# A change to a kernel

A Trainium2 kernel in raw Bass. Each change is traced through the code before it is run; then its result is given, and at the end why.

## The inputs

From the reference program:

~~~python
kernel_name = 'mk_xattn_ffn_d1_seqx_r4_17b2b6'
~~~

The reference program's inputs, by name, type and shape:

~~~text
x: float32 [1, 2048, 256]
ctx_1024: float32 [1, 1601, 256]
L0_xattn_w1: float32 [256, 1024]
L0_xattn_b1: float32 [1024]
L0_xattn_w2: float32 [1024, 256]
L0_xattn_b2: float32 [256]
L0_xattn_g1: float32 [256]
L0_xattn_beta1: float32 [256]
L0_xattn_g2: float32 [256]
L0_xattn_beta2: float32 [256]
L0_xattn_g3: float32 [256]
L0_xattn_beta3: float32 [256]
L0_ffn_wg: float32 [8, 256]
L0_ffn_w1: float32 [8, 512, 256]
L0_ffn_w3: float32 [8, 512, 256]
L0_ffn_w2: float32 [8, 256, 512]
~~~

## The kernel

This version passes the check below. Parts that the changes do not touch are left out, as marked.

~~~python
import numpy as np
import concourse.bass as bass
from concourse import mybir
from contextlib import ExitStack
F32, F16, U32, I32 = mybir.dt.float32, mybir.dt.float16, mybir.dt.uint32, mybir.dt.int32
ALU = mybir.AluOpType
ACT = mybir.ActivationFunctionType
X = mybir.AxisListType.X
P = 128
S, D = 2048, 256
L = 1601
DFF = 1024
NE, NI = 8, 512
TOP = 2
NT = S // P
KD = D // P
NZ = -(-L // P)
ZR = L - (NZ - 1) * P
KF = DFF // P
KI = NI // P
CH = 4 * P
TB = 4
NB = NT // TB
def full_tiles(blocks):
    return -(-(blocks * TB * TOP * P - NE * (P - 1)) // P)
PHASES = ((NB - 2, 0, full_tiles(NB - 2)),
          (NB - 1, full_tiles(NB - 2), full_tiles(NB - 1)),
          (NB, full_tiles(NB - 1), (TOP * S + NE * (P - 1)) // P))
EPS = 1e-5
WS = 64.0
SM = float(D) ** -0.5
MASKED = -60000.0
GS = 1024.0
SELF_SHIFT = -6.0
NP = KD * 2 + KI * D // CH
NJ = (TOP * S + NE * (P - 1)) // P
BL = NT
# ... lines 38 to 44 stand in the diff
def xattn_ffn_moe(nc, x, z, zT, w1, w2, wgT, we, b1, rows, out):
    with ExitStack() as ctx:
        def sb(name, shape, dt=F32):
            return ctx.enter_context(nc.sbuf_tensor(name, shape, dt))
        def sem(name):
            return ctx.enter_context(nc.semaphore(name))
        hrow = nc.dram_tensor("hrow", (S + SPARE * P, 2 * D), F16, kind="Internal").ap()
        ident = sb("ident", [P, P])
        ident16 = sb("ident16", [P, P], F16)
        mask = sb("mask", [P, P], F16)
        tri = sb("tri", [P, P], F16)
        ones = sb("ones", [P, P], F16)
        expo = sb("expo", [P, TB])
        bridge = sb("bridge", [P, 3])
        gap = sb("gap", [P, NJ])
        iota8 = sb("iota8", [P, NE])
        ebase = sb("ebase", [P, NE])
        cuts = sb("cuts", [P, NT])
        cutf = sb("cutf", [P, NT])
        tri8 = sb("tri8", [P, NE, NE])
        jot = sb("jot", [P, NJ])
# ... lines 66 to 72 left out
        arena = sb("arena", [P, NE * NP * 2 * CH], F16)
        ew = arena[:].rearrange("p (n a c) -> p n a c", a=2, c=CH)
        NA = NE * NP * 2 * CH
# ... lines 76 to 81 left out
        FREE0 = -(-NT * (DV + D) // (2 * CH))
        FREE1 = z0 // (2 * CH)
# ... lines 84 to 96 left out
        def row_cols(q, a, c):
            at, w = c * 2 * CH + a * (CH if c < 3 else P), CW[c]
            return prow[:, q, at:at + w]
        def prob_t(q, a, m, r):
            c, k = m // 4, m % 4
            at = q * 2 * NT * P + c * 2 * CH + a * (CH if c < 3 else P) + k * P
            return ph[:r, at:at + P]
        def ybT(u, a, k):
            if u == NB - 1 and a:
                return ph[:, 4096 + k * CH:4096 + (k + 1) * CH]
            return prow[:, k, ROW:ROW + CH] if a else ph[:, k * 2 * NT * P + ROW:k * 2 * NT * P + ROW + CH]
# ... lines 108 to 153 left out
        def q_row(t):
            return stage[:, t % 2, CH:PW].bitcast(F16)[:, :2 * D]
        def inside(buf, at, shape, dt=F32):
            n = int(np.prod(shape[1:]))
            v = buf[:].rearrange("p a b -> p (a b)")[:, at:at + n].bitcast(dt)
# ... lines 159 to 161 left out
        def route(j, at, shape, dt=F32):
            if j == 0:
                return inside(u, at, shape, dt)
            n = int(np.prod(shape[1:]))
            names = " ".join("abc"[:len(shape) - 1])
            return turned[:, at:at + n].bitcast(dt).rearrange(
# ... lines 168 to 178 left out
        def q_home(q, at, shape):
            v = stage[:, q, CH + at:CH + at + int(np.prod(shape[1:]))]
# ... lines 181 to 190 left out
        before = inside(qst, 7 * NJ, [P, NJ], U32)
# ... lines 192 to 206 left out
        def hot_rows(j):
            at = j * TB * TOP * P if j < NB - 1 else 5120
            return ph[:, at:at + TB * TOP * P].rearrange("p (k r) -> p k r", r=P)
# ... lines 210 to 218 left out
        ps = [ctx.enter_context(nc.psum_tensor(f"ps{n}", [P, CH], F32)) for n in range(8)]
        C_CH = -(-L // CH)
        CW = [CH] * (C_CH - 1) + [L - CH * (C_CH - 1)]
        psT = ps[4:6]
        psO = ps[6:8]
        psQ = ps[2:4]
        acc = ps[4:8]
        p16 = probT[:, 1].rearrange("p a t c -> p (a t c)").rearrange("p (s a c) -> p s a c", s=4, a=2)
        names = """vec_in b1_in x_pair x_in0 x_in1 x_in2 x_in3 consts fill_made z_in0 z_in1 z_in2 z_in3 stage_in0 stage_in1 st_hi st_lo
# ... lines 228 to 233 left out
            m_stat m_agg m_var m_rstd m_h m_hhi m_hlo h_t h_tr h_cp h_half r_logit r_lg r_rk r_used r_dl r_exp r_val r_cho r_rank r_run
            h_out x1_out fill_out r_count r_tab r_next r_made r_listed r_list chain links_p
            e_x0 e_x1 e_x2 e_x3 e_a0 e_a1 e_a2 e_a3 e_xtr e_xcp e_up e_sil e_act e_ahi e_alo e_down e_y
# ... lines 237 to 254 left out
        for k in range(KD):
            for a in range(0, DFF, CH):
                pieces.append((w1[k * P:(k + 1) * P, a:a + CH], wide(CH), w1s[:, 0, k, a:a + CH],
                               w1s[:, 1, k, a:a + CH], WS))
# ... lines 259 to 262 left out
        def expert_piece(n):
            return (we[n, :, :] if isinstance(n, int) else we[bass.ds(n, 1), :, :].rearrange("a p c -> p (a c)"),
                    wide(CH), ew[:, n, 0, :], ew[:, n, 1, :], WS)
# ... lines 266 to 273 left out
        def wait(eng, name, n):
            eng.wait_ge(sm[name], n)
# ... lines 276 to 299 left out
        def step_from(i):
            return sum(STEP_PIECES[:i]) + sum(len(CHUNK_PIECES[u]) for t, u in FIRST.items() if t < i)
# ... lines 302 to 306 left out
        def split_chunk(fn, eng, u, f):
            for n, at in enumerate(CHUNK_PIECES[u]):
                if at == f:
                    split_cross(fn, eng, chunk_from(u) + n)
        G_FF = N_SELF + len(cross)
        in_zT = -(-(z0 + 2 * NZ * D) // (2 * CH))
# ... lines 313 to 321 left out
        def rest_place(m):
            n = PLACE_OF[m % PLACES]
            if n < 4:
                return prob[:, 0, n * CH:(n + 1) * CH], f"z_in{n}", 16 * (N_SELF // SLOTS + m // PLACES + 1)
            if n < 6:
                q = (G_FF + n) % 2
                return stage[:, q, :CH], f"stage_in{q}", 16 * ((G_FF - N_SELF + 1 - q) // 2 + 1)
            return prob[:, 1, (n - 6) * CH:(n - 5) * CH], f"x_in{n - 6}", 32
# ... lines 330 to 367 left out
        NG = len(GROUPS)
        LAG = 2
        LAST_OF = [max(n for n, (j, _) in enumerate(GROUPS) if j == b) for b in range(NB)]
        def width_of(parts):
            return sum((TB - t0) * P for _, t0, _ in parts)
        L0_TRANS = {2: 1, 5: 2, 12: 3}
        L0_STATS = {2: 2, 9: 3}
        L0_NORM = {3: 2, 10: 3}
        L0_LOS = {2: 1, 5: 2, 12: 3}
        L0_VLO = {2: 1, 6: 2, 13: 3}
        S_ROWS = {LAST_OF[j] + LAG: j for j in range(NB - 1)}
        S_NORM = {LAST_OF[j] + LAG + 2: j for j in range(NB - 1)}
        FILL_AT = 8
        Q_AT = LAST_OF[2] + 3
        C_EARLY_AT = NG - 3
        SELF_PIECES = {7: 1}
        SELF_PIECES.update({s: 1 + s % 2 for s in range(14, 22)})
        SELF_PIECES.update({s: 2 - s % 2 for s in range(25, 33)})
        SELF_PIECES.update({s: 1 for s in range(33, NG)})
        assert sum(SELF_PIECES.values()) == N_SELF
# ... lines 388 to 395 stand in the diff
            return ps[2 - 2 * k] if u == NB - 1 else psT[k]
        def pv_sum(i):
            return ps[3][:, D:2 * D] if i == NT - 1 else psO[i % 2][:, :D]
        def q_cols(t):
# ... lines 400 to 421 stand in the diff
        def x_bank(n):
            if n < 2:
                return ps[2 - 2 * n][:, D:].bitcast(F16)
            return psT[n % 2][:, D:].bitcast(F16)
        block = ctx.enter_context(nc.Block())
        def store_x1(sp, j, tiles):
            wait(sp, "n_x1", j + 1)
            for n in tiles:
                sp.dma_start(out[n * P:(n + 1) * P, :], y[:, n, :]).then_inc(sm["x1_out"], 16)
        def h_turn(sp, j):
            wait(sp, "m_hlo", j + 1)
            for n in range(2):
                sp.dma_start_transpose(hT[:, 2 * n:2 * n + 2].rearrange("p m a k c -> p (m a k) c"),
                                       hs[:, 2 * n:2 * n + 2].rearrange("p m a d -> p (m a d)")
                                       ).then_inc(sm["h_t"], 16)
        def store_h(sp, j):
            wait(sp, "m_hlo", j + 1)
            sp.dma_start(hrow[j * TB * P:(j + 1) * TB * P, :].rearrange("(m p) c -> p m c", p=P),
                         hs.rearrange("p m a d -> p m (a d)")).then_inc(sm["h_out"], 16)
        @block.sync
        def _(sp):
# ... lines 443 to 487 left out
            for i in range(NT - 1):
# ... lines 489 to 509 left out
                for j, at in enumerate(FIRST_OUT):
                    if i in (at, at + 1):
                        store_x1(sp, j, range(j * TB + 2 * (i - at), j * TB + 2 * (i - at) + 2))
            def act_turn(n):
# ... lines 514 to 516 left out
                wait(sp, "e_alo", n + 1)
# ... lines 518 to 524 left out
            for n in range(NJ):
# ... lines 526 to 529 left out
                if n == H_AT:
# ... lines 531 to 534 left out
        def _(pool):
# ... lines 536 to 633 left out
            def rstd_of(pre, j):
                wait(pool, pre + "var", j + 1)
                g.tensor_tensor(rstd4[:], veps4[:], expo[:], ALU.pow).then_inc(sm[pre + "rstd"], 1)
            def out_scaled(j):
                rstd_of("n_", j)
# ... lines 639 to 673 left out
            def h_norm(j):
                rstd_of("m_", j)
# ... lines 676 to 708 left out
            rstd_of("n_", 2)
# ... lines 710 to 713 left out
            def gather(n):
# ... lines 715 to 719 left out
                wait(pool, "r_list", p + 1)
# ... lines 721 to 739 left out
                    if n % RING != 1:
                        pool.wait_ge(sm[f"e_add{(n - 2) % RING}"], done)
                    g.tensor_tensor(gap[:, n:n + 1], expo[:, 0:1], expo[:, 0:1], ALU.mult)
                wait(pool, "e_y", n + 1)
                g.indirect_dma_start(out[:rows_of(p), :], bass.IndirectOffsetOnAxis(ridx[:, n:n + 1], 0),
                                     ys[:, n % RING, :], None, compute_op=ALU.add
                                     ).then_inc(sm[f"e_add{n % RING}"], 16)
            gather(0)
            gather(1)
            out_adds(2)
            rstd_of("m_", 2)
            gather(2)
            gather(3)
            gather(4)
            rstd_of("n_", NB - 1)
            gather(5)
            gates(2)
            weigh(2)
            issued = 6
            for n in range(NJ):
                for _ in range(MOST):
# ... lines 761 to 770 stand in the diff
            add(NJ - 1)
        @block.scalar
        def _(act_):
            a = nc.scalar
            def copy(o, i):
                return a.activation(o, i, ACT.Copy)
            def l0_his(b):
                for k in range(KD):
                    wait(act_, "l0_tr", KD * b + k + 1)
                    copy(yT[:, 0, k, b * TB:(b + 1) * TB, :],
                         ps[2 + k][:].rearrange("p (m t) -> p m t", m=TB)).then_inc(sm["l0_hi"], 1)
                copy(yvh[:, b * TB:(b + 1) * TB, :D], y[:, b * TB:(b + 1) * TB, :]).then_inc(sm["l0_vhi"], 1)
            def c_exps(t, c):
                q, w = t % 2, CW[c]
                act_.wait_ge(sm["c_bias"], t + 1)
                a.activation(row_cols(q, 0, c), ps[c][:, :w], ACT.Exp, bias=nbias[:, q, :], scale=SM)
                a.activation(ps[c][:, :w], ps[c][:, :w], ACT.Exp, bias=nbias[:, q, :], scale=SM,
                             accum_out=esum[:, q, c:c + 1]).then_inc(sm["c_exp"], 1)
            def q_hi(t):
                if t > 2:
# ... lines 791 to 797 left out
            def s_exps(s):
                w = width_of(GROUPS[s][1])
                wait(act_, "s_scores", s + 1)
                a.activation(p16[:, s % 4, 0, :w], ps[s % 2][:, :w], ACT.Exp, bias=shift[:], scale=SM).then_inc(sm["s_exp"], 1)
                a.activation(ps[s % 2][:, :w], ps[s % 2][:, :w], ACT.Exp, bias=shift[:], scale=SM).then_inc(sm["s_exp"], 1)
# ... lines 803 to 844 left out
            def h_hi(j):
                wait(act_, "m_h", TB * (j + 1))
                if j:
                    wait(act_, "h_out", 16 * j)
                copy(hs[:, :, 0, :], h4).then_inc(sm["m_hhi"], 1)
            def h_copy(j, n):
                wait(act_, "h_tr", 2 * (j - 2) + n + 1)
                copy(hT[:, 2 * n:2 * n + 2].rearrange("p m a k c -> p (m a k c)"),
                     h_bank(j, n)[:].bitcast(F16)).then_inc(sm["h_cp"], 1)
# ... lines 854 to 859 left out
            def ffn(u):
                for f in range(KF):
# ... lines 862 to 866 left out
                    if u == 1 and f == 2:
                        h_hi(0)
                    if u == NB - 1 and f == 6:
                        out_scaled(2)
                    if u > 1:
                        for m in REST_AT[u].get(f, ()):
# ... lines 873 to 884 left out
            h_hi(1)
# ... lines 886 to 894 left out
            def silu(n, q):
                act_.wait_ge(sm["e_up"], n + 1)
                a.activation(sil[:, q, :], ps[2 * q][:], ACT.Silu, scale=1.0 / WS).then_inc(sm["e_sil"], 1)
            def act_hi(n, s):
# ... lines 899 to 901 left out
                copy(arow[:, s, 0, :], ps[2 * (s % 2) + 1][:]).then_inc(sm["e_ahi"], 1)
            def e_step(n, s, nxt=True):
                silu(n, s % 2)
                if nxt:
                    x_copy(n + 1, 1 - s % 2)
                act_hi(n, s)
            def weighted(n, s):
                act_.wait_ge(sm["e_down"], n + 1)
                wait(act_, "r_list", [p for p in range(3) if n >= PHASES[p][1]][-1] + 1)
                if n < RING:
                    wait(act_, "x1_out", 16 * TB * (NB - 2))
                else:
                    act_.wait_ge(sm[f"e_add{s}"], 4 * (n - s))
                a.activation(ys[:, s, :], psO[s % 2][:, :D], ACT.Copy, scale=rgate[:, n:n + 1]).then_inc(sm["e_y"], 1)
            x_copy(0, 0)
            x_copy(1, 1)
            a.activation(shift[:], shift[:], ACT.Silu)
            silu(0, 0)
            h_hi(2)
            x_copy(2, 0)
            act_hi(0, 0)
            silu(1, 1)
            h_copy(2, 0)
            act_hi(1, 1)
            x_copy(3, 1)
            h_copy(2, 1)
            for n in range(2, E_LOOP):
# ... lines 929 to 941 stand in the diff
            copy(actT[:, (NJ - 1) % RING, 0].rearrange("p k c -> p (k c)"),
                 last_bank(0)).then_inc(sm["e_lcp"], 1)
        @block.tensor
        def _(pe):
            t = nc.tensor
            def mm3(o, lhs, rhs, first, last):
                for n, (a, b) in enumerate(PARTS):
                    r = t.matmul(o, lhs(a), rhs(b), start=first and n == 0, stop=last and n == 2)
                return r
            def l0_trans(b):
                if b:
                    wait(pe, "l0_lo", KD * b)
                for m in range(TB):
                    wait(pe, "l0_nrm", TB * b + m + 1)
                    for k in range(KD):
                        r = t.transpose(ps[2 + k][:, m * P:(m + 1) * P], y[:, b * TB + m, k * P:(k + 1) * P], ident[:])
                        if m == TB - 1:
                            r.then_inc(sm["l0_tr"], 1)
            def q_trans(t):
                wait(pe, "s_y", t // TB + 1)
# ... lines 962 to 968 left out
            def c_scores(t_, cs, first=False):
# ... lines 970 to 974 left out
                for c in cs:
# ... lines 976 to 988 left out
                    for k in range(KD):
                        r = mm3(ps[c][:, :w], lambda a: qT[:, q, a, k, :],
                                lambda b: zTs[:, b, k, c * CH:c * CH + w], k == 0, k == KD - 1)
# ... lines 992 to 995 left out
            def first_scores():
                for n, (k, a, b) in enumerate(((0, 0, 0), (1, 0, 0), (0, 0, 1), (0, 1, 0), (1, 0, 1), (1, 1, 0))):
# ... lines 998 to 1001 left out
                    t.matmul(ps[0][:], yT[:, a, k, 0, :], yT[:, b, k, 0:TB, :], start=n == 0, stop=False)
                t.matmul(ps[0][:, :P], ident16[:], mask[:], start=False, stop=True).then_inc(sm["s_scores"], 1)
            def s_scores(s):
# ... lines 1005 to 1008 left out
                for n, (kt, t0, at) in enumerate(parts):
                    o = ps[s % 2][:, at:at + (TB - t0) * P]
# ... lines 1011 to 1014 left out
                    if diag:
                        r = t.matmul(ps[s % 2][:, at:at + P], ident16[:], mask[:], start=False, stop=True)
                r.then_inc(sm["s_scores"], 1)
            def s_pv(s):
                j, parts = GROUPS[s]
                wait(pe, "s_lo", s + 1)
                for kt, t0, at in parts:
                    wait(pe, "l0_vlo", kt // TB + 1)
                    for m in range(t0, TB):
# ... lines 1024 to 1027 left out
                        hi = p16[:, s % 4, 0, at + (m - t0) * P:at + (m - t0 + 1) * P]
                        lo = p16[:, s % 4, 1, at + (m - t0) * P:at + (m - t0 + 1) * P]
# ... lines 1030 to 1060 left out
            def c_pv(i):
# ... lines 1062 to 1066 left out
                else:
                    pe.wait_ge(sm["c_lo"], C_CH * NT)
                    wait(pe, "r_lg", 2)
# ... lines 1070 to 1109 left out
            def down(u, f):
# ... lines 1111 to 1118 left out
                for m in range(TB):
                    r = mm3(ps[4 + m][:, :D], lambda a: hidT[:, a, g % 4, m * P:(m + 1) * P],
# ... lines 1121 to 1125 left out
            def h_trans(j, half):
                wait(pe, "m_hlo", j + 1)
                if j < NB - 1:
                    pe.wait_ge(sm["c_lo"], C_CH * NT)
                for m in range(2):
                    for a in range(2):
                        for k in range(KD):
                            c = (m * 2 * KD + a * KD + k) * P
                            r = t.transpose(h_bank(j, half)[:].bitcast(F16)[:, c:c + P],
                                            hs[:, 2 * half + m, a, k * P:(k + 1) * P], ident16[:])
                r.then_inc(sm["h_tr"], 1)
            def logits(j):
                if j < 2:
                    wait(pe, "h_t", 32 * (j + 1))
                    pe.wait_ge(sm["c_lo"], C_CH * (AFTER_OF[j + 1] + 2))
                else:
                    wait(pe, "h_cp", min(2 * (j - 1), 3))
                if j == NB - 1:
                    wait(pe, "h_half", 1)
                for m in range(TB):
                    for k in range(KD):
                        r = mm3(lg_cols(j)[:, m * NE:(m + 1) * NE], lambda a: hT[:, m, a, k, :],
                                lambda b: wgs[:, b, k, :], k == 0, k == KD - 1)
                r.then_inc(sm["r_logit"], 1)
            def ranks(j):
                wait(pe, "consts", 25)
                wait(pe, "r_cho", j + 1)
                if j:
                    wait(pe, "r_run", j)
                for m in range(TB):
                    n = j * TB + m
                    o = rk_cols(j)[:, m * NE:(m + 1) * NE]
                    r = t.matmul(o, tri[:], cho[:, n, :], start=True, stop=n == 0)
                    for b in range(m):
                        r = t.matmul(o, ones[:], cho[:, j * TB + b, :], start=False, stop=j == 0 and b == m - 1)
                    if j:
                        r = t.matmul(o, ones[:], run[:, j - 1, :], start=False, stop=True)
                r.then_inc(sm["r_rank"], 1)
            def counts(p):
                wait(pe, "r_run", PHASES[p][0])
                t.matmul(count_cols(p), ones[:], run[:, PHASES[p][0] - 1, :], start=True,
                         stop=True).then_inc(sm["r_count"], 1)
            def make_lists(p):
                wait(pe, "r_made", p + 1)
                n = TB * TOP
                for k in range(pairs_of(p)):
                    r = t.matmul(list_cols(p), hot_rows(k // n)[:, k % n, :],
                                 spread(p)[:, k].rearrange("p a n -> p (a n)"),
                                 start=k == 0, stop=k == pairs_of(p) - 1)
                r.then_inc(sm["r_listed"], 1)
            for i in range(NT - 2):
# ... lines 1177 to 1194 left out
                if u:
                    logits(u - 1)
# ... lines 1197 to 1203 left out
                if u:
                    ranks(u - 1)
# ... lines 1206 to 1214 left out
            logits(1)
# ... lines 1216 to 1221 left out
            ranks(1)
            counts(0)
# ... lines 1224 to 1250 left out
            def e_ups(n, q):
                at = expert[n]
                pe.wait_ge(sm["e_xcp"], n + 1)
                if not (isinstance(n, int) and n < 2):
                    pe.wait_ge(sm["e_alo"], n - 1)
                for h in range(2):
                    for k in range(KD):
                        r = mm3(ps[2 * q + h][:], lambda a: xT[:, q, a * KD + k, :],
                                lambda b: ew[:, at + (k * 2 + h), b, :], k == 0, k == KD - 1)
# ... lines 1260 to 1262 left out
            def e_downs(n, s):
                q = s % 2
                at = expert.pop(n)
# ... lines 1266 to 1271 left out
                for k in range(KI):
                    r = mm3(psO[q][:, :D], lambda a: actT[:, s, a, k, :],
                            lambda b: ew[:, at + (2 * KD + k // 2), b, (k % 2) * D:(k % 2 + 1) * D],
# ... lines 1275 to 1279 left out
            make_lists(0)
            up(3, 6)
            down(3, 4)
            up(3, 7)
            down(3, 5)
            wait(pe, "f_lo", KF * NB - 2)
            x_trans(0, 0)
            down(3, 6)
            wait(pe, "f_lo", KF * NB - 1)
            x_trans(1, 1)
            wait(pe, "r_tab", 1)
            expert_of(0)
            down(3, 7)
            wait(pe, "f_lo", KF * NB)
            wait(pe, "st_lo", G_FF + R_UPS)
            wait(pe, "e_xcp", 2)
            e_ups(0, 0)
            wait(pe, "n_u", NT)
            x_trans(2, 2)
            wait(pe, "r_list", 1)
            e_ups(1, 1)
# ... lines 1301 to 1320 stand in the diff
                    routing_read(2)
                if n == BEHIND:
                    wait(pe, "r_lg", NB - 1)
                    wait(pe, "st_lo", G_FF + len(rest))
                if n >= BEHIND:
                    e_downs(n - BEHIND, (n - BEHIND) % RING)
# ... lines 1327 to 1348 stand in the diff
            e_downs(NJ - 3, (NJ - 3) % RING)
            def last_turn():
                for a, done in enumerate(("e_ahi", "e_alo")):
                    wait(pe, done, NJ)
                    for k in range(KI):
                        r = t.transpose(last_bank(a)[:, k * P:(k + 1) * P],
                                        arow[:, (NJ - 1) % RING, a, k * P:(k + 1) * P], ident16[:])
                    r.then_inc(sm["e_ltr"], 1)
            e_downs(NJ - 2, (NJ - 2) % RING)
            last_turn()
            e_downs(NJ - 1, (NJ - 1) % RING)
        @block.vector
        def _(dve):
            v = nc.vector
            links = [0]
            def link(ins):
                links[0] += 1
                ins.then_inc(sm["chain"], 1)
                dve.wait_ge(sm["chain"], links[0])
            def aggregate4(pre, b):
# ... lines 1369 to 1391 left out
            def l0_los(b):
                for k in range(KD):
                    wait(dve, "l0_hi", KD * b + k + 1)
                    v.tensor_tensor(yT[:, 1, k, b * TB:(b + 1) * TB, :],
                                    ps[2 + k][:].rearrange("p (m t) -> p m t", m=TB),
# ... lines 1397 to 1420 left out
            def maxes(pre, q, c, w, scores):
                dve.wait_ge(sm[pre + "scores"], scores)
                v.tensor_reduce(cmax[:, q, c:c + 1], ps[c][:, :w], X, ALU.max).then_inc(sm[pre + "cmax"], 1)
# ... lines 1424 to 1452 left out
            def between(ones_, others):
                for n in range(max(len(ones_), len(others))):
                    for part in (ones_, others):
                        if n < len(part):
                            part[n]()
# ... lines 1458 to 1469 left out
            def s_los(s):
                w = width_of(GROUPS[s][1])
                wait(dve, "s_exp", 2 * (s + 1))
                v.tensor_tensor(p16[:, s % 4, 1, :w], ps[s % 2][:, :w], p16[:, s % 4, 0, :w],
# ... lines 1474 to 1531 left out
            v.memset(prow[:, :, 2 * CH * 3:ROW].rearrange("p q (a c) -> p q a c", a=2)[:, :, :, ZR:], 0.0)
            def c_los(t, c):
                q, w = t % 2, CW[c]
                dve.wait_ge(sm["c_exp"], C_CH * t + c + 1)
                v.tensor_tensor(row_cols(q, 1, c), ps[c][:, :w], row_cols(q, 0, c),
# ... lines 1537 to 1560 left out
            def c_step(i):
# ... lines 1562 to 1572 left out
                between(early[1:], own)
# ... lines 1574 to 1601 left out
            def out_tile(j, m):
# ... lines 1603 to 1605 left out
                v.scalar_tensor_tensor(y[:, n, :], ps[4 + m][:, :D], 1.0 / WS, y[:, n, :],
# ... lines 1607 to 1622 left out
            def first_out(j):
                wait(dve, "n_rstd", j + 1)
                wait(dve, "n_cen", 2 * TB)
                wait(dve, "f_xb", j + 1)
                for m in range(TB):
                    r = v.scalar_tensor_tensor(blk(j, m), blk(j, m), rstd4[:, m:m + 1], xin[:, j % 2, m, :], ALU.mult,
                                               ALU.add)
                r.then_inc(sm["n_x1"], 1)
# ... lines 1631 to 1633 left out
            def x1_aggr(j):
                wait(dve, "m_stat", TB * (j + 1))
                aggregate4("m_", j)
            def h_norm(j):
                if j:
                    wait(dve, "r_logit", j)
                normalise4("m_", lambda m: y[:, j * TB + m, :], lambda m: h4[:, m, :], j, "m_h")
            def h_lo(j):
                wait(dve, "m_hhi", j + 1)
                v.tensor_tensor(hs[:, :, 1, :], h4, hs[:, :, 0, :], ALU.subtract).then_inc(sm["m_hlo"], 1)
            def choose_read(j):
                wait(dve, "r_logit", j + 1)
                if j:
                    dve.wait_ge(sm["c_scores"], C_CH * NT)
                else:
                    dve.wait_ge(sm["c_nrm"], AFTER_OF[1] + 1)
                v.tensor_scalar(logit(j).rearrange("p m e -> p (m e)"), lg_cols(j), 1.0 / WS, None,
                                ALU.mult).then_inc(sm["r_lg"], 1)
            def choose(j):
                wait(dve, "r_lg", j + 1)
                for m in range(TB):
                    r = v.max(top(j)[:, m, :], logit(j)[:, m, :])
                link(r)
                for m in range(TB):
                    r = v.max_index(topi(j)[:, m, :], top(j)[:, m, :], logit(j)[:, m, :])
                link(r)
                if j:
                    wait(dve, "r_exp", j)
                v.tensor_tensor(dl[:], top(j)[:, :, 1], top(j)[:, :, 0], ALU.subtract).then_inc(sm["r_dl"], 1)
                link(v.tensor_copy(topf[:], topi(j)[:, :, 0:TOP]))
                for c in range(TOP):
                    r = v.tensor_tensor(oh(j)[:, c], iota8[:].unsqueeze(1).broadcast_to([P, TB, NE]),
                                        topf[:, :, c].unsqueeze(2).broadcast_to([P, TB, NE]), ALU.is_equal)
                link(r)
                v.tensor_tensor(cho[:, j * TB:(j + 1) * TB, :], oh(j)[:, 0], oh(j)[:, 1], ALU.add).then_inc(sm["r_cho"], 1)
                wait(dve, "r_cho", j + 1)
                link(v.tensor_reduce(bsum, cho[:, j * TB:(j + 1) * TB, :].rearrange("p m e -> p e m"), X, ALU.add))
                if j:
                    v.tensor_tensor(run[:, j, :], run[:, j - 1, :], bsum, ALU.add).then_inc(sm["r_run"], 1)
                else:
                    v.tensor_copy(run[:, j, :], bsum).then_inc(sm["r_run"], 1)
            def place_read(j):
                wait(dve, "r_rank", j + 1)
                if 0 < j < NB - 1:
                    wait(dve, "r_count", j)
                v.tensor_tensor(slot(j), rk_cols(j).rearrange("p (m e) -> p m e", m=TB),
                                ebase[:].unsqueeze(1).broadcast_to([P, TB, NE]), ALU.add).then_inc(sm["r_rk"], 1)
            def place(j):
                wait(dve, "r_rk", j + 1)
                b = slice(j * TB, (j + 1) * TB)
                link(v.tensor_tensor(oh(j), oh(j), slot(j).unsqueeze(1).broadcast_to([P, TOP, TB, NE]), ALU.mult))
                link(v.tensor_reduce(slotf.rearrange("p m c -> p c m"), oh(j), X, ALU.add))
                link(v.tensor_copy(sloti, slotf))
                link(v.tensor_scalar(rowi, sloti, P - 1, None, ALU.bitwise_and))
                v.tensor_copy(places[:, b, :], rowi)
                link(v.tensor_tensor(keys[:, b, :], sloti, rowi, ALU.subtract))
            def rows_hot(j):
                b = slice(j * TB, (j + 1) * TB)
                k = TB * TOP
                dve.wait_ge(sm["c_pv"], NT - 1 if j < 2 else NT)
                link(v.tensor_tensor(hot_rows(j), iotaP[:].unsqueeze(1).broadcast_to([P, k, P]),
                                     places[:, b, :].rearrange("p t c -> p (t c)").unsqueeze(2).broadcast_to([P, k, P]),
                                     ALU.is_equal))
            def tiles_hot(p):
                _, n0, n1 = PHASES[p]
                k, n = pairs_of(p), n1 - n0
                dve.wait_ge(sm["c_pv"], NT)
                link(v.scalar_tensor_tensor(hot_tiles(p), tkey[:, n0:n1].unsqueeze(1).broadcast_to([P, k, n]), float(P),
                                            keys.rearrange("p t c -> p (t c)")[:, :k].unsqueeze(2).broadcast_to([P, k, n]),
                                            ALU.mult, ALU.is_equal))
            def spread_vals(p, which=range(3)):
                _, n0, n1 = PHASES[p]
                k, n = pairs_of(p), n1 - n0
                wait(dve, "r_val", PHASES[p][0])
                for a in which:
                    r = v.tensor_tensor(spread(p)[:, :, a, :], hot_tiles(p),
                                        vals[:, a].rearrange("p t c -> p (t c)")[:, :k].unsqueeze(2).broadcast_to([P, k, n]),
                                        ALU.mult)
                if which[-1] == 2:
                    r.then_inc(sm["r_made"], 1)
            def list_read(p):
                _, n0, n1 = PHASES[p]
                wait(dve, "r_listed", p + 1)
                o = list_cols(p).rearrange("p (a n) -> p a n", a=3)
                v.tensor_scalar(rgate[:, n0:n1], o[:, 1, :], 1.0 / (GS * WS), None, ALU.mult)
                if p < 2:
                    link(v.tensor_scalar(ridx[:, n0:n1], o[:, 0, :], -1.0, None, ALU.add))
                else:
                    link(v.scalar_tensor_tensor(padded, o[:, 0, :], 0.0, padi[:, :n1 - n0], ALU.is_equal, ALU.mult))
                    link(v.scalar_tensor_tensor(ridx[:, n0:n1], o[:, 0, :], -1.0, padded, ALU.add, ALU.add))
                v.scalar_tensor_tensor(rgate[:, n0:n1], o[:, 2, :], 1.0 / (GS * WS), rgate[:, n0:n1], ALU.mult,
                                       ALU.add).then_inc(sm["r_list"], 1)
            def table_counts(p):
                wait(dve, "r_count", p + 1)
                if p == 0:
                    for q in range(2):
                        dve.wait_ge(sm[f"c_q{q}"], 16 * ((NT - 5 + q) // 2 + 1))
                cut = cuts if p == 2 else cutf
                v.tensor_tensor(used, count_cols(p).unsqueeze(2).broadcast_to([P, NE, NT]),
                                cut[:].unsqueeze(1).broadcast_to([P, NE, NT]), ALU.is_gt).then_inc(sm["r_used"], 1)
# ... lines 1734 to 1747 left out
            def table_keys(p):
                _, n0, n1 = PHASES[p]
                nj, n = n1 - n0, NE - 1
                pa, ju, at = past[:, :nj, :], jump[:, :nj, :], slice(n0, n1)
                if p:
                    link(v.scalar_tensor_tensor(skip[:, :n], rem[:, :n], -1.0, more[:, :n], ALU.mult, ALU.add))
                else:
                    link(v.tensor_scalar(skip[:], rem[:], -1.0, float(BL), ALU.mult, ALU.add))
                link(v.tensor_tensor(ju, pa, skip[:, :n].unsqueeze(1).broadcast_to([P, nj, n]), ALU.mult))
                link(v.tensor_reduce(tabf[:, 1, at], ju, X, ALU.add))
                if p:
                    link(v.scalar_tensor_tensor(tkey[:, at], tabf[:, 1, at], taken[:, 0:1], jot[:, :nj], ALU.add, ALU.add))
                else:
                    link(v.tensor_tensor(tkey[:, at], tabf[:, 1, at], jot[:, :nj], ALU.add))
            def table_experts(p):
                _, n0, n1 = PHASES[p]
                at = slice(n0, n1)
                link(v.tensor_reduce(tabf[:, 0, at], past[:, :n1 - n0, :], X, ALU.add))
                v.tensor_scalar(tab[:, 0, at], tabf[:, 0, at], float(NP), None, ALU.mult).then_inc(sm["r_tab"], 1)
# ... lines 1767 to 1791 left out
            def rest_los(un, f):
                for m in REST_AT[un].get(f, ()):
                    rest_lo(dve, m)
            for i in range(NT - 2):
# ... lines 1796 to 1814 left out
                if un:
                    h_lo(un - 1)
                split_chunk(split_lo, dve, un, 2)
                for f in range(3, KF):
                    hid_lo(un, f)
                    split_chunk(split_lo, dve, un, f)
                    if un and f == 5:
                        choose_read(un - 1)
# ... lines 1823 to 1825 left out
                if un:
                    place_read(un - 1)
# ... lines 1828 to 1834 left out
            h_lo(1)
# ... lines 1836 to 1850 left out
            choose_read(1)
# ... lines 1852 to 1858 left out
            place_read(1)
            table_counts(0)
# ... lines 1861 to 1879 left out
            table_keys(0)
            hid_lo(3, 2)
            table_experts(0)
# ... lines 1883 to 1885 left out
            tiles_hot(0)
            spread_vals(0)
            centre(2, (0, 1))
            hid_lo(3, 5)
            list_read(0)
# ... lines 1891 to 1907 left out
            def gated(n, q):
                dve.wait_ge(sm["e_sil"], n + 1)
                v.scalar_tensor_tensor(ps[2 * q + 1][:], ps[2 * q + 1][:], 1.0 / WS, sil[:, q, :], ALU.mult,
                                       ALU.mult).then_inc(sm["e_act"], 1)
            def act_lo(n, s):
                dve.wait_ge(sm["e_ahi"], n + 1)
                v.tensor_tensor(arow[:, s, 1, :], ps[2 * (s % 2) + 1][:], arow[:, s, 0, :],
                                ALU.subtract).then_inc(sm["e_alo"], 1)
            def weighted(n, s):
# ... lines 1917 to 1920 left out
                v.tensor_scalar(ys[:, s, :], psO[s % 2][:, :D], rgate[:, n:n + 1], None,
                                ALU.mult).then_inc(sm["e_y"], 1)
            def e_step(n, s, out=None):
                o = n - BEHIND if out is None else out
                gated(n, s % 2)
                weighted(o, o % RING)
                act_lo(n, s)
            j = NB - 1
            gated(0, 0)
            h_lo(2)
            act_lo(0, 0)
            rest_lo(dve, 11)
            gated(1, 1)
            for m in range(TB):
                out_stats(j, m)
            act_lo(1, 1)
            out_moments(j)
            rest_lo(dve, 12)
            for n in range(2, E_LOOP):
                gated(n, n % 2)
                if n == 2:
                    choose_read(2)
                    choose(2)
                if n == 3:
                    place_read(2)
                    table_counts(1)
                if n == 4:
                    table_starts(1)
                if n == 5:
# ... lines 1950 to 1970 stand in the diff
                if n == 3:
                    place(2)
                if n == 4:
                    table_keys(1)
                if n == 5:
# ... lines 1976 to 2003 stand in the diff
                e_step(n, n % RING)
            weighted(NJ - 4, (NJ - 4) % RING)
            e_step(NJ - 1, (NJ - 1) % RING, NJ - 3)
            wait(dve, "e_ltr", 2)
            v.tensor_copy(actT[:, (NJ - 1) % RING, 1].rearrange("p k c -> p (k c)"),
                          last_bank(1)).then_inc(sm["e_lcp"], 1)
            weighted(NJ - 2, (NJ - 2) % RING)
            weighted(NJ - 1, (NJ - 1) % RING)
def kernel(**inputs):
    import concourse.bacc as bacc
    from concourse.bass_utils import run_bass_kernel_spmd
    a = {k: np.asarray(v) for k, v in inputs.items()}
    f = "L0_xattn_"
    ctx_ = a["ctx_1024"][0]
    w13 = np.stack([a["L0_ffn_w1"].transpose(0, 2, 1), a["L0_ffn_w3"].transpose(0, 2, 1)], axis=1)
    w13 = w13.reshape(NE, 2, KD, P, NI).transpose(0, 2, 1, 3, 4).reshape(NE, 2 * KD, P, CH)
    w2t = a["L0_ffn_w2"].transpose(0, 2, 1).reshape(NE, KI // 2, 2, P, D).transpose(0, 1, 3, 2, 4)
    arrays = {
        "x_in": a["x"][0],
        "z_in": ctx_,
# ... lines 2024 to 2027 left out
        "we_in": np.concatenate([w13, w2t.reshape(NE, KI // 2, P, CH)], axis=1).reshape(NE * NP, P, CH),
# ... lines 2029 to 2031 left out
    arrays = {k: np.ascontiguousarray(v) for k, v in arrays.items()}
    nc = bacc.Bacc("TRN2", target_bir_lowering=False, num_devices=1)
    args = [nc.dram_tensor(k, v.shape, mybir.dt.from_np(v.dtype), kind="ExternalInput").ap()
            for k, v in arrays.items()]
# ... lines 2036 to 2039 left out
~~~

## The check

Each version is built for the chip and then run in the instruction-level simulator with its race detector on. The run must end, and the outputs must be finite and agree with the reference within bounds. A version can fail by a data race, a semaphore race, a deadlock, NaN or inf, wrong values, a read of memory that it has not written, or a refusal by the build. The simulator fills memory that was never written with NaN and refuses most reads of bytes that still belong to an earlier tile. The race detector takes semaphore waits and drains, with what follows from them, as order. Queue order serves between TensorE's matmuls and transposes, except in the row-tile case below; on another engine it does not order a compute instruction's write after an earlier compute instruction's read, whatever the distance. It also counts as data races, when nothing orders them, two engines on one PSUM bank and 32-partition quadrant, reads included; two matmuls from different row tiles of one tiling mode into one bank and quadrant; and two Pool instructions in which different Q7 cores both read or both write the same 16 partitions, the cores being counted from each operand's start partition. A wait on an engine's compute instruction covers its earlier compute instructions. Most reads of SBUF or PSUM bytes last written under another tensor's name are refused, padding included.

## Change 1, to the kernel above

~~~diff
--- before.py
+++ after.py
@@ -38,7 +38,7 @@
 PW = 832
 PARTS = ((0, 0), (0, 1), (1, 0))
 RING, AHEAD, BEHIND = 4, 8, 3
-GATHERS_FROM = {1: 4, 2: 11}
+GATHERS_FROM = {1: 4, 2: 10}
 MOST = 2
 SPARE = 4
 WARM, WARM_ON = 10, 3
@@ -388,8 +388,8 @@
         def pieces_at(s):
             n = sum(SELF_PIECES[b] for b in SELF_PIECES if b < s)
             return range(n, n + SELF_PIECES.get(s, 0))
-        H_AT, LOGITS_AT, RANKS_AT = 10, 11, 12
-        LISTS_AT = {7: 1, RANKS_AT + 3: 2}
+        H_AT, LOGITS_AT, RANKS_AT = 9, 10, 11
+        LISTS_AT = {6: 1, RANKS_AT + 3: 2}
         E_LOOP = 17
         ACT_END = 14
         def psY(u, k):
@@ -400,22 +400,26 @@
             return psQ[t][:, P:P + D] if t < 2 else psT[0][:, :D]
         def psU(f):
             return ps[f % 3]
-        def spare(n):
-            return 2 - 2 * (n % 2)
+        def behind(n):
+            return psT[n % 2]
         def h_bank(j, half):
-            return psO[half] if j == 2 else ps[spare(H_AT) + half]
+            if j == 2:
+                return psO[half]
+            return ps[3 - 2 * ((H_AT + 1) % 2)] if half else behind(H_AT)
         def lg_cols(j):
             if j < 2:
                 return ps[3][:, P:P + TB * NE]
-            return (psO[0] if j == 2 else ps[spare(LOGITS_AT)])[:, :TB * NE]
+            return (psO[0] if j == 2 else behind(LOGITS_AT))[:, :TB * NE]
         def rk_cols(j):
             if j < 2:
                 return ps[3][:, P + TB * NE:P + 2 * TB * NE]
-            return (psO[1] if j == 2 else ps[spare(RANKS_AT) + 1])[:, :TB * NE]
+            return (psO[1] if j == 2 else behind(RANKS_AT))[:, :TB * NE]
         def count_cols(p):
-            return (ps[3], psO[1], ps[spare(RANKS_AT)])[p][:, CH - NE:]
+            if p == 2:
+                return behind(RANKS_AT)[:, TB * NE:(TB + 1) * NE]
+            return (ps[3], psO[1])[p][:, CH - NE:]
         def list_cols(p):
-            bank = ps[3] if p == 0 else ps[spare([n for n in LISTS_AT if LISTS_AT[n] == p][0])]
+            bank = ps[3] if p == 0 else behind([n for n in LISTS_AT if LISTS_AT[n] == p][0])
             return bank[:, :3 * (PHASES[p][2] - PHASES[p][1])]
         def last_bank(a):
             return ps[2 - 2 * ((NJ - 1) % 2) + a][:].bitcast(F16)[:, :CH]
@@ -761,10 +765,10 @@
                     if n and issued < min(NJ, n + AHEAD) and n >= GATHERS_FROM.get(phase_of(issued), 0):
                         gather(issued)
                         issued += 1
+                if n == 4:
+                    rstd_of("m_", NB - 1)
                 if n:
                     add(n - 1)
-                if n == 4:
-                    rstd_of("m_", NB - 1)
                 if n == LOGITS_AT - 3:
                     gates(NB - 1)
                     weigh(NB - 1)
@@ -929,13 +933,13 @@
                 silu(n, n % 2)
                 if n > 2:
                     x_copy(n + 1, 1 - n % 2)
-                if n == H_AT:
-                    h_copy(NB - 1, 0)
-                if n == H_AT - 1:
-                    h_hi(NB - 1)
                 act_hi(n, n % RING)
                 if BEHIND <= n < ACT_END:
                     weighted(n - BEHIND, (n - BEHIND) % RING)
+                if n == H_AT - 1:
+                    h_hi(NB - 1)
+                if n == H_AT:
+                    h_copy(NB - 1, 0)
             for n in range(E_LOOP, NJ):
                 e_step(n, n % RING, n + 1 < NJ)
             wait(act_, "e_ltr", 1)
@@ -1301,20 +1305,27 @@
             h_trans(2, 0)
             h_trans(2, 1)
             x_trans(3, 3)
-            def halves_read():
-                wait(pe, "h_cp", 3)
-                wait(pe, "h_half", 1)
             def routing_read(j):
                 wait(pe, "r_rk", j + 1)
                 wait(pe, "r_used", j - (NB - 3) + 1)
-            def e_step(n, s, nxt=True, between=None, banks=None):
+            def e_step(n, s, nxt=True):
                 q = s % 2
-                if banks:
-                    banks()
+                if n == H_AT + 2:
+                    wait(pe, "h_half", 1)
                 e_ups(n, q)
-                if between:
+                if n == 2:
+                    wait(pe, "e_alo", 2)
+                    logits(2)
+                if n == H_AT + 1:
                     wait(pe, "e_alo", n)
-                    between()
+                    h_trans(NB - 1, 1)
+                    wait(pe, "h_cp", 3)
+                if n == LOGITS_AT + 1:
+                    wait(pe, "r_lg", NB)
+                if n == RANKS_AT + 1:
+                    routing_read(NB - 1)
+                if n - 1 in LISTS_AT:
+                    wait(pe, "r_list", LISTS_AT[n - 1] + 1)
                 if nxt:
                     x_trans(n + 1, (s + 1) % RING)
                 if n == BEHIND + 1:
@@ -1327,22 +1338,19 @@
                 if n == BEHIND:
                     ranks(2)
                     counts(1)
+                if n == H_AT:
+                    h_trans(NB - 1, 0)
+                if n == LOGITS_AT:
+                    logits(NB - 1)
+                if n == RANKS_AT:
+                    ranks(NB - 1)
+                    counts(2)
+                if n in LISTS_AT:
+                    make_lists(LISTS_AT[n])
                 if n == NJ - 2:
                     e_downs(NJ - 4, (NJ - 4) % RING)
-            def h_pair(j):
-                h_trans(j, 0)
-                h_trans(j, 1)
-            def routed(j):
-                ranks(j)
-                counts(j - (NB - 3))
-            work = {2: lambda: logits(2), H_AT: lambda: h_pair(NB - 1), LOGITS_AT: lambda: logits(NB - 1), RANKS_AT: lambda: routed(NB - 1)}
-            read = {H_AT: lambda: halves_read(), LOGITS_AT: lambda: wait(pe, "r_lg", NB),
-                    RANKS_AT: lambda: routing_read(NB - 1)}
-            for at, p in LISTS_AT.items():
-                work[at] = lambda p=p: make_lists(p)
-                read[at] = lambda p=p: wait(pe, "r_list", p + 1)
             for n in range(2, E_LOOP):
-                e_step(n, n % RING, n > 2, work.get(n), read.get(n - 1))
+                e_step(n, n % RING, n > 2)
             for n in range(E_LOOP, NJ - 1):
                 e_step(n, n % RING)
             e_ups(NJ - 1, (NJ - 1) % 2)
@@ -1950,21 +1958,16 @@
                     rows_hot(2)
                 if n == 6:
                     centre(j, (0, 1))
-                if LISTS_AT.get(n) == 1:
-                    list_read(1)
-                if n == H_AT - 1:
-                    h_lo(j)
-                if n == H_AT:
+                if n == 7:
+                    first_out(j)
+                if n == H_AT + 1:
                     wait(dve, "h_tr", 4)
                     v.tensor_copy(hT[:, 2:4].rearrange("p m a k c -> p (m a k c)"),
                                   h_bank(j, 1)[:].bitcast(F16)).then_inc(sm["h_half"], 1)
-                if n == LOGITS_AT:
-                    choose_read(j)
-                if n == RANKS_AT:
-                    place_read(j)
-                    table_counts(2)
-                if LISTS_AT.get(n) == 2:
-                    list_read(2)
+                if n == 12:
+                    table_keys(2)
+                if n == 13:
+                    spread_vals(2, (1,))
                 if n >= ACT_END:
                     weighted(n - BEHIND, (n - BEHIND) % RING)
                 act_lo(n, n % RING)
@@ -1976,28 +1979,33 @@
                     tiles_hot(1)
                     spread_vals(1)
                 if n == 6:
+                    list_read(1)
+                    table_experts(1)
                     centre(j, (2, 3))
-                    table_experts(1)
                 if n == 7:
-                    first_out(j)
                     for m in range(TB):
                         x1_stats(j, m)
                     x1_aggr(j)
                 if n == 8:
                     h_norm(j)
                     table_rest(1)
+                    h_lo(j)
                 if n == LOGITS_AT:
+                    choose_read(j)
                     choose(j)
                 if n == RANKS_AT:
+                    place_read(j)
+                    table_counts(2)
                     place(j)
                     table_starts(2)
-                if n == RANKS_AT + 1:
-                    table_keys(2)
+                if n == 12:
+                    tiles_hot(2)
+                    spread_vals(2, (0,))
+                if n == 13:
                     rows_hot(j)
-                if n == RANKS_AT + 2:
-                    tiles_hot(2)
-                    spread_vals(2)
-                if n == RANKS_AT + 3:
+                    spread_vals(2, (2,))
+                if n == 14:
+                    list_read(2)
                     table_experts(2)
                     table_rest(2)
             for n in range(E_LOOP, NJ - 1):
~~~

### Trace

1. The diff in order.
   - `GATHERS_FROM[2]` goes 11 to 10.
   - `H_AT, LOGITS_AT, RANKS_AT` become 9, 10, 11; `LISTS_AT` becomes {6: 1, 14: 2}.
   - `spare` (ps[0] or ps[2]) becomes `behind(n) = psT[n % 2]`, ps[4] or ps[5]. `h_bank`, `lg_cols`, `rk_cols`, `count_cols` and `list_cols` move with it.
   - Pool: `rstd_of("m_", 3)` moves before `add(3)`.
   - ScalarE: `h_hi(3)` and `h_copy(3, 0)` move to the end of steps 8 and 9.
   - TensorE: callbacks become inline waits and calls; the routing work goes to the end of a step.
   - VectorE: the readers of the `behind` banks move after `act_lo`; `table_keys(2)`, `tiles_hot(2)` and the `spread_vals(2)` parts move.

2. Constants. NT = 16, NB = 4, NJ = 5112 // 128 = 39. `full_tiles(2)` = 9 and `full_tiles(3)` = 17, so PHASES = (2,0,9), (3,9,17), (4,17,39). The banks are: h half 0 in ps[5]; h half 1 in `ps[3 - 2 * (10 % 2)]` = ps[3]; logits in ps[4]; ranks(3) in ps[5] columns 0-31; counts(2) in ps[5] columns 32-39; lists(1) in ps[4], 24 columns; lists(2) in ps[4], 66 columns. All fit 512 columns.

3. Does `behind(n)` meet the x transposes? `x_bank(n)` for n ≥ 2 is `psT[n % 2][:, D:]`, the same bank. At the end of step n, x_bank(n) has been read, because `e_ups(n)` waits `e_xcp` ≥ n + 1. The next x_trans into that bank is x_trans(n + 2), in step n + 1. The waits before it are: step 7, `r_list` ≥ 2; step 10, `h_cp` ≥ 3; step 11, `r_lg` ≥ 4; step 12, `routing_read(3)` with `r_rk` ≥ 4 and `r_used` ≥ 3; step 15, `r_list` ≥ 3. Each covers the reader of the moved bank before reuse.

4. Is `h_trans(3, 1)` in ps[3] safe? It stands in step 10 after `e_ups(10)`, which writes ps[0] and ps[1]. `wait(pe, "e_alo", n)` with n = 10 covers act_lo(9), the last reader of ps[3] for tile 9; that in turn waited for `e_ahi` 10. The next writer is `e_ups(11)`, preceded by `if n == H_AT + 2: wait(pe, "h_half", 1)`. The copy raising `h_half` waits `h_tr` ≥ 4, which is this fourth transpose group. Both sides are ordered.

5. Can the h chain lock? VectorE step 8 runs h_norm(3), raising `m_h` to 16, then h_lo(3) waits `m_hhi` ≥ 4. ScalarE runs h_hi(3) at the end of its step 8, after act_hi(8), which VectorE's act_lo(8) had needed. TensorE's `h_trans(3, 0)` at the end of step 9 waits `m_hlo` ≥ 4, and ScalarE's `h_copy(3, 0)` at the end of step 9 waits `h_tr` ≥ 3. TensorE step 10 then waits `h_cp` ≥ 3. Nothing earlier waits on something later; no cycle.

6. Does Pool's earlier `rstd_of("m_", 3)` stall add(3) for ever? It waits `m_var` ≥ 4, from x1_aggr(3) in VectorE step 7. At ScalarE steps 7, 8 and 9 weighted(4), (5) and (6) need the additions 0, 1 and 2, already issued. Addition 3 is first needed by weighted(7) in ScalarE step 10. At Pool n = 4 gather(9) waits `r_list` ≥ 2, given in VectorE step 6 after make_lists(1) at the end of TensorE step 6, whose `r_made` 2 comes from step 5. No cycle. At n = 7 gates(3) and weigh(3) rest on choose(3) in VectorE step 10, while the additions held behind them serve later steps: addition 7 is first needed in step 14. The bodies of gates and weigh are left out.

7. Logits at step 10: `logits(3)` waits `h_cp` ≥ 3 and `h_half` ≥ 1, both already reachable. choose_read(3) reads ps[4] on `r_logit` 4. TensorE writes nothing more to ps[4] until x_trans(12), behind `r_lg` 4. e_ups(11) writes ps[2] and ps[3]. That pair of accesses is ordered.

8. Ranks at step 11. TensorE now runs `ranks(NB - 1)` and then `counts(2)`. ranks(3) ends with `r.then_inc(sm["r_rank"], 1)`, value 4, having written ps[5][:, 0:32]. counts(2) then waits `r_run` ≥ 4, given by choose(3) in VectorE step 10, and writes `behind(RANKS_AT)[:, TB * NE:(TB + 1) * NE]` = ps[5][:, 32:40], on all 128 partitions. Does VectorE stay off ps[5] until that write is done?

9. VectorE step 11, after act_lo(11), runs `place_read(3)`: `wait(dve, "r_rank", j + 1)`, then `if 0 < j < NB - 1: wait(dve, "r_count", j)`. With j = 3 and NB - 1 = 3 the condition is false, so only `r_rank` ≥ 4 is waited. It then reads rk_cols(3) = ps[5][:, :32]. For j = 1 and j = 2 the clause does wait `r_count` 1 and 2, where rank and count share ps[3] and psO[1] = ps[7].

10. Could another wait supply the order? act_lo(11) waits `e_ahi` ≥ 12, which follows from e_ups(11), before counts(2) on the TensorE queue. `wait(dve, "r_count", 3)` stands in table_counts(2), after place_read. On the other side, counts(2) waits only `r_run`, raised before place_read. So once `r_rank` is 4, the VectorE read and the TensorE count matmul both touch ps[5], unordered. In the old layout the two lay in ps[spare(12) + 1] = ps[3] and ps[2], where the missing wait did no harm.

11. Do disjoint columns excuse it? The Trainium skill's page on PSUM states that two engines on one bank and 32-partition quadrant at once collide, disjoint columns included, and that guarding goes by bank × quadrant. The check counts this as a data race.

12. Remaining places. list_read(2) at step 14 waits `r_listed` 3, and make_lists(2) waits `r_made` 3, raised only by `spread_vals(2, (2,))` in step 13; parts 0 and 1 precede it on VectorE, so the wait covers them. table_keys(2) at step 12 precedes tiles_hot(2) and links its results. Gather 17 at Pool n = 10 waits `r_list` 3 from step 14, while step 14's weighted(11) needs only addition 7. No further fault is seen; the aliases of `spread` are left out.

13. Weighing: the build has nothing to refuse, no deadlock is found up to step 11, and the values would likely be finite. The unordered pair in ps[5] holds on every schedule in the waits. The forecast is a data race: place_read(3) on VectorE against counts(2) on TensorE.

Verdict before the run: it fails with a data race (chance of passing: 4 in 100).

### Result

The version failed with a data race.

~~~text
PsumBankConflict: PSUM bank conflict (core 0): DVE READ(ps5) and the earlier PE WRITE(ps5) both use PSUM bank 5, partitions 0-31, and nothing orders them: the earlier instruction is PE instruction #2858 and engine DVE is only synchronized with PE instructions through #2857.
Prior Instruction I-7443 :  PE Matmult wait:S[r_run]>=4 out=[dt.float32@ps5_set+32:[[512, 128], [1, 8]]] in=[dt.float16@qst_set+968:[[1024, 128], [1, 8]], dt.float16@ones_set:[[128, 128], [1, 128]]] start_tensor_calc=True stop_tensor_calc=True tile_size=(128, 128) tile_position=(0, 0)  update:S[r_count]++1
Current Instruction I-13291 : DVE TensorTensor wait:S[r_rank]>=4 out=[dt.float32@qT_set+160:[[512, 128], [1, 32]]] in=[dt.float32@ps5_set:[[512, 128], [1, 32]], dt.float32@ebase_set:[[8, 128], [0, 4], [1, 8]]] op=AluOpType.add  update:S[r_rk]++1
~~~

## Trying a fix

Steps 8 to 10 of the trace found this fault. PE instruction #2858 is the matmul of `counts(2)`, writing ps5 from column 32. The VectorE read of ps5 in `place_read(3)` waits only `r_rank` ≥ 4, which covers #2857. The read must also wait for `r_count` 3.

~~~diff
--- before.py
+++ after.py
@@ -1683,5 +1683,5 @@
             def place_read(j):
                 wait(dve, "r_rank", j + 1)
-                if 0 < j < NB - 1:
+                if j:
                     wait(dve, "r_count", j)
                 v.tensor_tensor(slot(j), rk_cols(j).rearrange("p (m e) -> p m e", m=TB),
~~~

For j = 3 the read of ps5 now waits `r_count` ≥ 3, raised by `counts(2)`. That matmul needs `r_run` 4 from `choose(3)` in VectorE step 10, before `place_read(3)`, so no cycle arises. The values for j = 1 and 2 are unchanged. The next TensorE writer of ps5 stays behind `routing_read(3)`. The remaining risk is a fault in the later steps 12 to 14, where the aliases of the spread tables are left out. Chance of passing: 84 in 100.

The patched version passed the check.

The run confirms that the added wait for `r_count` 3 orders the read after `counts(2)` and that no second fault showed; it was not run on a chip. The patch cures the fault. It gives up only the overlap of `place_read(3)` with the count matmul, which the shared bank forbids. Calling `counts(2)` before `ranks(NB - 1)` on TensorE would be another place to mend; no run tested that.

## Why change 1 failed

The rule is in the check's text and in the Trainium skill's PSUM page: two engines in one bank and quadrant collide, disjoint columns included. In the passing kernel `rk_cols(3)` was in `ps[spare(RANKS_AT) + 1]` and `count_cols(2)` in `ps[spare(RANKS_AT)]`, two separate banks, which made the skipped wait harmless. On a chip an overlap would raise `PSUM_COLLISION` and could return wrong data; how often the two overlap is not run.

The trace in hindsight. The forecast was right. Steps 8 to 10 decided it, and step 11 gave the rule. Recounted, the phases (2,0,9), (3,9,17), (4,17,39), the columns 0-31 and 32-39 and the old banks ps[3] and ps[2] all hold. Step 6 left gates and weigh open, step 12 the aliases of `spread`; the patched version, which differs from the failing one only in the condition, shows that no fault the check reports sat there.

To carry over. When a change puts two PSUM results into one bank and 32-partition quadrant, check that each access by one engine is ordered, before or after, against every access there by another engine, also where the columns differ. Test any conditional wait with the index at which the sharing is new.
